# First raw-Bass version of a grouped convolution with context bias, int8 fake-quantised dense layer and residual, pipelined over five engines with hand-placed semaphores

A Trainium2 kernel in raw Bass, reviewed for correctness before it was run.

## The reference

~~~python
import numpy as np
import jax
import jax.numpy as jnp
def _softmax(x, axis=-1):
    return jax.nn.softmax(x, axis=axis)
def _gelu(x):
    return jax.nn.gelu(x, approximate=True)
def _silu(x):
    return jax.nn.silu(x)
def _sigmoid(x):
    return jax.nn.sigmoid(x)
def _layernorm(x, axis=-1, eps=1e-05):
    m = jnp.mean(x, axis=axis, keepdims=True)
    v = jnp.var(x, axis=axis, keepdims=True)
    return (x - m) / jnp.sqrt(v + eps)
def _scatter_add(tgt, idx, src, axis=0):
    return tgt.at[idx].add(src)
def _segment_sum(src, seg, n):
    return jax.ops.segment_sum(src, seg, n)
kernel_name = 'mk_adaln_ffn_d1_seqx_r4_39654d'
def setup_inputs(seed: int=0):
    np.random.seed(seed)
    _w = jnp.asarray
    def _rec_inputs():
        import jax
        import jax.numpy as jnp
        _rk = jax.random.key(seed)
        x = -0.000125 + 0.9999 * jax.random.normal(jax.random.fold_in(_rk, 1), (64, 64, 1024), jnp.float32)
        _lenS = 64 - jax.random.randint(jax.random.fold_in(_rk, 7), (64,), 0, max(1, 64 // 4) + 1, jnp.int32)
        _lenS2 = 64 - jax.random.randint(jax.random.fold_in(_rk, 8), (64,), 0, max(1, 64 // 4) + 1, jnp.int32)
        cond_128 = 0.0061147 + 1.02565 * jax.random.normal(jax.random.fold_in(_rk, 11), (64, 128), jnp.float32)
        fside_S_0 = -0.022604 + 0.987366 * jax.random.normal(jax.random.fold_in(_rk, 12), (64,), jnp.float32)
        return (x, cond_128, fside_S_0)
    x, cond_128, fside_S_0 = _rec_inputs()
    def _L0_cond_setup():
        import jax, jax.numpy as jnp
        import numpy as np
        from jax import lax
        N, C_IN, L = (32, 64, 1024)
        C_OUT, K, GROUPS = (64, 9, 4)
        C_DIM, PAD, STRIDE = (128, 4, 1)
        key = jax.random.key(seed)
        k1, k2, k3, k4, k5 = jax.random.split(key, 5)
        x = jax.random.normal(k1, (N, C_IN, L), dtype=jnp.float32)
        c = jax.random.normal(k2, (N, C_DIM), dtype=jnp.float32)
        weight = jax.random.normal(k3, (C_OUT, C_IN // GROUPS, K), dtype=jnp.float32)
        c_weight = jax.random.normal(k4, (C_OUT, C_DIM), dtype=jnp.float32)
        bias = jax.random.normal(k5, (C_OUT,), dtype=jnp.float32)
        return {'x': x, 'c': c, 'weight': weight, 'c_weight': c_weight, 'bias': bias}
    _L0_cond_all = _L0_cond_setup()
    _L0_cond_in = {k: v for k, v in _L0_cond_all.items() if k in ('weight', 'c_weight')}
    del _L0_cond_all
    def _L0_ffn_setup():
        import jax, jax.numpy as jnp
        import numpy as np
        def _fake_quant(x, bits, axis):
            bound = float(2 ** (bits - 1) - 1)
            absmax = jax.lax.stop_gradient(jnp.max(jnp.abs(x), axis=axis, keepdims=True))
            scale = absmax / bound
            scale = jnp.where(scale == 0.0, jnp.ones_like(scale), scale)
            s = x / scale
            clipped = jnp.clip(s, -bound, bound)
            rounded = clipped + jax.lax.stop_gradient(jnp.round(clipped) - clipped)
            return rounded * scale
        key = jax.random.key(seed)
        k1, k2, k3 = jax.random.split(key, 3)
        B, S, D, F = (4, 512, 1024, 1024)
        x = jax.random.normal(k1, (B, S, D), dtype=jnp.float32)
        kernel = jax.random.normal(k2, (D, F), dtype=jnp.float32) / np.sqrt(D)
        bias = jax.random.normal(k3, (F,), dtype=jnp.float32) * 0.01
        return {'x': x, 'kernel': kernel, 'bias': bias}
    _L0_ffn_all = _L0_ffn_setup()
    _L0_ffn_in = {k: v for k, v in _L0_ffn_all.items() if k in ('kernel', 'bias')}
    del _L0_ffn_all
    return {'x': x, 'cond_128': cond_128, 'fside_S_0': fside_S_0, 'L0_cond_weight': _L0_cond_in['weight'], 'L0_cond_c_weight': _L0_cond_in['c_weight'], 'L0_ffn_kernel': _L0_ffn_in['kernel'], 'L0_ffn_bias': _L0_ffn_in['bias']}
def reference(x, cond_128, fside_S_0, L0_cond_weight, L0_cond_c_weight, L0_ffn_kernel, L0_ffn_bias):
    import jax
    import jax.numpy as jnp
    def _L0_cond_ref(x, c, weight, c_weight, bias):
        import jax, jax.numpy as jnp
        import numpy as np
        from jax import lax
        N, C_IN, L = (32, 64, 1024)
        C_OUT, K, GROUPS = (64, 9, 4)
        C_DIM, PAD, STRIDE = (128, 4, 1)
        out = lax.conv_general_dilated(x, weight, window_strides=(STRIDE,), padding=[(PAD, PAD)], dimension_numbers=('NCH', 'OIH', 'NCH'), feature_group_count=GROUPS)
        ctx = jnp.einsum('nd,od->no', c, c_weight)
        out = out + ctx[:, :, None] + bias[None, :, None]
        return out
    def _L0_ffn_ref(x, kernel, bias):
        import jax, jax.numpy as jnp
        import numpy as np
        def _fake_quant(x, bits, axis):
            bound = float(2 ** (bits - 1) - 1)
            absmax = jax.lax.stop_gradient(jnp.max(jnp.abs(x), axis=axis, keepdims=True))
            scale = absmax / bound
            scale = jnp.where(scale == 0.0, jnp.ones_like(scale), scale)
            s = x / scale
            clipped = jnp.clip(s, -bound, bound)
            rounded = clipped + jax.lax.stop_gradient(jnp.round(clipped) - clipped)
            return rounded * scale
        xq = _fake_quant(x, bits=8, axis=-1)
        kq = _fake_quant(kernel, bits=8, axis=0)
        y = jnp.einsum('bsd,df->bsf', xq, kq)
        bq16 = _fake_quant(bias, bits=16, axis=-1)
        y = y + bq16[None, None, :]
        out = _fake_quant(y, bits=8, axis=-1)
        return out
    x = x + _L0_ffn_ref(_L0_cond_ref(x, cond_128, L0_cond_weight, L0_cond_c_weight, fside_S_0), L0_ffn_kernel, L0_ffn_bias)
    return x
_drawn_inputs = setup_inputs
def setup_inputs(seed=0):
    import zlib
    import numpy as np
    out = dict(_drawn_inputs(seed))
    spreads = {}
    factors = {'L0_ffn_bias': 52.705}
    for name, (base, spread) in spreads.items():
        noise = np.random.default_rng([zlib.crc32(name.encode()), seed]).standard_normal(out[name].shape)
        drawn = base * np.exp(spread * noise) if base else spread * noise
        out[name] = jnp.asarray(drawn.astype(out[name].dtype))
    for name, factor in factors.items():
        out[name] = (out[name] * factor).astype(out[name].dtype)
    return out
~~~

## The kernel

A first version; none has passed the check yet.

The kernel fuses a grouped 9-tap convolution, a conditioning bias, an 8-bit fake-quantised dense layer, output fake quantisation and the residual add over 32 tiles of 128 rows. The convolution runs as matmuls over host-made windows with float32r hi/lo splits, and the context enters the same PSUM bank through a selector matmul of three bf16 parts. Each engine runs its own software-pipelined step function with two-slot buffers: static steps at both ends, and a dynamic loop unrolled by two in the middle. The dense weights are quantised once during the prologue, borrowing the dense PSUM banks to turn and spread the per-column scales while the first tiles are already in flight.

~~~python
from contextlib import ExitStack
import concourse.bass as bass
from concourse import mybir
ALU = mybir.AluOpType
ACT = mybir.ActivationFunctionType
F32 = mybir.dt.float32
F32R = mybir.dt.float32r
BF16 = mybir.dt.bfloat16
I16 = mybir.dt.int16
AX_X = mybir.AxisListType.X
P = 128
N, C, L = 64, 64, 1024
GROUPS, TAPS, C_DIM = 4, 9, 128
CG = C // GROUPS
Q = P // CG
BLOCKS = L // Q
WIN = BLOCKS + 1
PAD = TAPS // 2
TILES = N * C // P
NG = 2 * GROUPS
F = 1024
HALF = 512
PARTS = 3
CK = PARTS * TILES
TINY = 2.0 ** -126
LAG = 4
UNROLL = 2
def build(nc, xw, xr, wt, cond_t, cw_t, cond_bias, ker, bias, out):
    with ExitStack() as ctx:
        def sb(name, shape, dt):
            return ctx.enter_context(nc.sbuf_tensor(name, shape, dt))
        def ps(name, shape):
            return ctx.enter_context(nc.psum_tensor(name, shape, F32))
        def sem(name):
            return ctx.enter_context(nc.semaphore(name))
        ident = sb("ident", [P, P], F32)
        zeros = sb("zeros", [P, P], F32)
        select = sb("select", [CK, TILES], BF16)
        w_raw = sb("w_raw", [P, 2, Q, GROUPS, CG], F32)
        w_hi = sb("w_hi", [P, 2, GROUPS, Q, CG], F32R)
        w_lo = sb("w_lo", [P, 2, GROUPS, Q, CG], F32R)
        condt = sb("condt", [C_DIM, N], F32)
        cond3 = sb("cond3", [C_DIM, 2, PARTS, TILES], F32)
        cwt = sb("cwt", [C_DIM, C], F32)
        cbias = sb("cbias", [CK, C], F32)
        ctx_f = sb("ctx_f", [CK, 2, C], F32)
        ctx_rest = sb("ctx_rest", [CK, 2, 2, C], F32)
        ctx_part = sb("ctx_part", [CK, PARTS, 2, C], BF16)
        ctx3 = sb("ctx3", [CK, 2, C], BF16)
        k_raw = sb("k_raw", [P, Q, F], F32)
        k_max = sb("k_max", [P, F], F32)
        k_maxt = sb("k_maxt", [P, Q], F32)
        k_scale = sb("k_scale", [P, Q], F32)
        k_inv = sb("k_inv", [P, Q], F32)
        k_scale_b = sb("k_scale_b", [P, F], F32)
        k_inv_b = sb("k_inv_b", [P, F], F32)
        k_int = sb("k_int", [P, 2, F], I16)
        kq = sb("kq", [P, Q, F], BF16)
        b_row = sb("b_row", [P, F], F32)
        b_stat = sb("b_stat", [P, 4], F32)
        b_int = sb("b_int", [P, F], I16)
        bq = sb("bq", [P, F], F32)
        xwin = sb("xwin", [P, 2, NG * WIN], F32)
        x_hi = sb("x_hi", [P, 2, NG * WIN], F32R)
        x_lo = sb("x_lo", [P, 2, NG * WIN], F32R)
        col_max = sb("col_max", [P, P], F32)
        row_max = sb("row_max", [P, 2], F32)
        row_scale = sb("row_scale", [P, 2], F32)
        row_inv = sb("row_inv", [P, 2], F32)
        inv_b = sb("inv_b", [P, P], F32)
        a_int = sb("a_int", [P, Q, P], I16)
        a_t = sb("a_t", [P, 2, Q, P], BF16)
        y = sb("y", [P, 2, F], F32)
        y_max = sb("y_max", [P, 2], F32)
        y_scale = sb("y_scale", [P, 2], F32)
        y_inv = sb("y_inv", [P, 2], F32)
        y_int = sb("y_int", [P, F], I16)
        xrow = sb("xrow", [P, 2, F], F32)
        o_sb = sb("o_sb", [P, 2, F], F32)
        conv_ps = ps("conv_ps", [P, 2, 2, HALF])
        dense_ps = ps("dense_ps", [P, 2, HALF])
        colt_ps = ps("colt_ps", [P, HALF])
        invb_ps = ps("invb_ps", [P, HALF])
        s = {name: sem(name) for name in (
            "w_in", "cond_in", "k_in", "b_in", "w_zero", "ident_zero", "ident_made", "select_made",
            "cond_made", "ctx_mm", "ctx_sum", "ctx_p1", "ctx_r1", "ctx_p2", "ctx_r2", "ctx_p3", "ctx_made",
            "w_hi_made", "w_made", "k_max_made", "k_turned", "k_maxt_made", "k_scale_made",
            "k_inv_made", "k_scale_spread", "k_scale_copied", "k_inv_spread", "k_inv_copied",
            "k_rounded", "k_made", "b_max_made", "b_scale_made", "b_inv_made", "b_rounded", "b_made",
            "hi_made", "lo_made", "conv_made", "col_max_made", "col_turned", "row_max_made",
            "row_scale_made", "row_inv_made", "inv_spread", "inv_copied", "a_rounded", "a_made",
            "dense_made", "scaled", "biased", "y_max_made", "y_scale_made", "y_inv_made",
            "y_rounded", "y_dequantised", "summed")}
        xwin_in = [sem("xwin_in0"), sem("xwin_in1")]
        xrow_in = [sem("xrow_in0"), sem("xrow_in1")]
        stored = [sem("stored0"), sem("stored1")]
        block = ctx.enter_context(nc.Block())
        def wait(eng, name, value):
            if isinstance(value, int) and value <= 0:
                return
            eng.wait_ge(s[name] if isinstance(name, str) else name, value)
        def steps(eng, step, first, last):
            lo = LAG + UNROLL
            hi = TILES - UNROLL
            for k in range(first, lo):
                step(k, k % UNROLL, k // UNROLL)
            with eng.Fori(lo // UNROLL, hi // UNROLL) as pair:
                for par in range(UNROLL):
                    step(pair * UNROLL + par, par, pair)
            for k in range(hi, last):
                step(k, k % UNROLL, k // UNROLL)
        def there(t):
            return not isinstance(t, int) or 0 <= t < TILES
        def transfers(pair, par, ahead):
            return pair + (par + ahead) // UNROLL + 1
        @block.sync
        def _(sp):
            for ns in range(2):
                sp.dma_start(xwin[:, ns, :], xw[ns]).then_inc(xwin_in[ns], 16)
            for part in range(4):
                sp.dma_start(k_raw[:, 2 * part:2 * part + 2, :],
                             ker.rearrange("(b q) f -> b q f", q=Q)[:, 2 * part:2 * part + 2, :]
                             ).then_inc(s["k_in"], 16)
            def step(k, par, pair):
                if there(k + 2):
                    wait(sp, "lo_made", k + 1)
                    sp.dma_start(xwin[:, par, :], xw[k + 2]).then_inc(xwin_in[par], 16)
                if there(k - 2):
                    wait(sp, "summed", k - 3)
                    sp.dma_start(xrow[:, par, :], xr[k - 2]).then_inc(xrow_in[par], 16)
                if there(k - 5):
                    wait(sp, "summed", k - 4)
                    sp.dma_start(out[k - 5], o_sb[:, 1 - par, :]).then_inc(stored[1 - par], 16)
            steps(sp, step, 0, TILES + LAG + 1)
            for par in range(2):
                sp.wait_ge(stored[par], 16 * (TILES // 2))
        @block.gpsimd
        def _(pool):
            pool.memset(w_raw[:], 0.0).then_inc(s["w_zero"], 1)
            pool.memset(zeros[:], 0.0).then_inc(s["ident_zero"], 1)
            pool.wait_ge(s["ident_zero"], 1)
            pool.affine_select(out=ident[:], in_=zeros[:], compare_op=ALU.not_equal, fill=1.0,
                               base=0, pattern=[[-1, P]], channel_multiplier=1
                               ).then_inc(s["ident_made"], 1)
            def step(k, par, pair):
                t = k + 1
                if there(t):
                    wait(pool, "hi_made", t + 1)
                    wait(pool, "conv_made", t - 1)
                    pool.tensor_tensor(x_lo[:, 1 - par, :], xwin[:, 1 - par, :],
                                       x_hi[:, 1 - par, :].bitcast(F32), ALU.subtract
                                       ).then_inc(s["lo_made"], 1)
                for t, h, p in ((k - 3, 1, 1 - par), (k - 2, 0, par)):
                    if h == 0 and there(k - 4):
                        wait(pool, "y_dequantised", k - 3)
                        wait(pool, xrow_in[par], 16 * transfers(pair, par, -4))
                        pool.tensor_tensor(o_sb[:, par, :], o_sb[:, par, :], xrow[:, par, :],
                                           ALU.add).then_inc(s["summed"], 1)
                    if there(t):
                        wait(pool, "b_made", 1)
                        wait(pool, "scaled", 2 * t + h + 1)
                        hs = slice(h * HALF, (h + 1) * HALF)
                        pool.tensor_tensor(y[:, p, hs], y[:, p, hs], bq[:, hs], ALU.add
                                           ).then_inc(s["biased"], 1)
            steps(pool, step, -1, TILES + LAG)
        @block.scalar
        def _(act):
            act.dma_start(condt[:], cond_t).then_inc(s["cond_in"], 16)
            act.dma_start(cwt[:], cw_t).then_inc(s["cond_in"], 16)
            act.dma_start(cbias[:], cond_bias.partition_broadcast(CK)).then_inc(s["cond_in"], 16)
            act.wait_ge(s["w_zero"], 1)
            for w in range(2 * Q):
                q0, q1 = max(0, w - TAPS + 1), min(Q - 1, w)
                k0 = TAPS - 1 - w + q0
                act.dma_start(w_raw[(w % Q) * CG:(w % Q + 1) * CG, w // Q, q0:q1 + 1],
                              wt[:, k0:k0 + q1 - q0 + 1]).then_inc(s["w_in"], 16)
            act.dma_start(b_row[:], bias.partition_broadcast(P)).then_inc(s["b_in"], 16)
            def hi_part(t, p, nth):
                wait(act, xwin_in[p], 16 * nth)
                wait(act, "conv_made", t - 1)
                act.copy(x_hi[:, p, :], xwin[:, p, :]).then_inc(s["hi_made"], 1)
            hi_part(0, 0, 1)
            act.wait_ge(s["w_in"], 16 * 2 * Q)
            for ch in range(2):
                act.copy(w_hi[:, ch], w_raw[:, ch].rearrange("p q g o -> p g q o")
                         ).then_inc(s["w_hi_made"], 1)
            hi_part(1, 1, 1)
            act.wait_ge(s["b_inv_made"], 1)
            act.activation(b_int[:], b_row[:], ACT.Copy, scale=b_stat[:, 2:3]
                           ).then_inc(s["b_rounded"], 1)
            act.wait_ge(s["b_rounded"], 1)
            act.activation(bq[:], b_int[:], ACT.Copy, scale=b_stat[:, 1:2]
                           ).then_inc(s["b_made"], 1)
            def step(k, par, pair):
                t = k + 1
                if there(t) and not (isinstance(t, int) and t < 2):
                    hi_part(t, 1 - par, transfers(pair, par, 1))
                t = k - 4
                if there(t):
                    wait(act, "y_inv_made", t + 1)
                    act.activation(y_int[:], y[:, par, :], ACT.Copy, scale=y_inv[:, par:par + 1]
                                   ).then_inc(s["y_rounded"], 1)
                    wait(act, stored[par], 16 * (transfers(pair, par, -4) - 1))
                    wait(act, "y_rounded", t + 1)
                    act.activation(o_sb[:, par, :], y_int[:], ACT.Copy,
                                   scale=y_scale[:, par:par + 1]).then_inc(s["y_dequantised"], 1)
                t = k - 1
                if there(t):
                    wait(act, "inv_spread", t + 1)
                    wait(act, "a_rounded", t)
                    act.copy(inv_b[:], invb_ps[:, 0:P]).then_inc(s["inv_copied"], 1)
                if isinstance(k, int) and k == 1:
                    act.wait_ge(s["k_scale_spread"], 1)
                    act.copy(k_scale_b[:], dense_ps[:].rearrange("p h f -> p (h f)")
                             ).then_inc(s["k_scale_copied"], 1)
                    act.wait_ge(s["k_inv_spread"], 1)
                    act.copy(k_inv_b[:], dense_ps[:].rearrange("p h f -> p (h f)")
                             ).then_inc(s["k_inv_copied"], 1)
            steps(act, step, 0, TILES + LAG)
        @block.tensor
        def _(pe):
            pe.wait_ge(s["cond_made"], 1)
            for ns in range(2):
                mm = pe.matmul(colt_ps[0:CK, ns * C:(ns + 1) * C],
                               cond3[:, ns].rearrange("d p t -> d (p t)"), cwt[:],
                               start=True, stop=True)
            mm.then_inc(s["ctx_mm"], 1)
            def conv(t, p):
                wait(pe, "lo_made", t + 1)
                wait(pe, "a_rounded", t - 1)
                for ns in range(2):
                    bank = conv_ps[:, p, ns, :]
                    pe.matmul(bank, select[:, bass.ds(t, 1)].to_broadcast([CK, P]),
                              ctx3[:, ns].rearrange("k (g o) -> k g o", g=GROUPS).unsqueeze(2)
                              .to_broadcast([CK, GROUPS, Q, CG]),
                              start=True, stop=False, skip_group_check=True)
                    for g in range(GROUPS):
                        for ch in range(2):
                            at = (ns * GROUPS + g) * WIN + ch
                            hi, lo = x_hi[:, p, at:at + BLOCKS], x_lo[:, p, at:at + BLOCKS]
                            for x, w in ((lo, w_hi), (hi, w_lo), (hi, w_hi)):
                                mm = pe.matmul(bank[:, g * P:(g + 1) * P], x,
                                               w[:, ch, g].rearrange("p q o -> p (q o)"),
                                               start=False, stop=False, skip_group_check=True)
                mm.then_inc(s["conv_made"], 1)
            def turn_max(t):
                wait(pe, "col_max_made", t + 1)
                wait(pe, "row_max_made", t)
                pe.transpose(colt_ps[:, 0:P], col_max[:], ident[:]).then_inc(s["col_turned"], 1)
            def spread_inv(t, p):
                wait(pe, "row_inv_made", t + 1)
                wait(pe, "inv_copied", t)
                pe.matmul(invb_ps[:, 0:P], row_inv[:, p:p + 1].to_broadcast([P, P]), ident[:],
                          start=True, stop=True).then_inc(s["inv_spread"], 1)
            def dense(t, p, h):
                if h == 0:
                    wait(pe, "a_made", t + 1)
                wait(pe, "scaled", 2 * t - 1 + h)
                for q in range(Q):
                    mm = pe.matmul(dense_ps[:, h, :], a_t[:, p, q, :],
                                   kq[:, q, h * HALF:(h + 1) * HALF],
                                   start=(q == 0), stop=(q == Q - 1))
                mm.then_inc(s["dense_made"], 1)
            def kernel_scales():
                pe.wait_ge(s["k_max_made"], 1)
                flat = dense_ps[:].rearrange("p h f -> p (h f)")
                for j in range(F // P):
                    mm = pe.transpose(flat[:, j * P:(j + 1) * P], k_max[:, j * P:(j + 1) * P],
                                      ident[:])
                mm.then_inc(s["k_turned"], 1)
                for src, ready, done in ((k_scale, "k_inv_made", "k_scale_spread"),
                                         (k_inv, "k_scale_copied", "k_inv_spread")):
                    pe.wait_ge(s[ready], 1)
                    for j in range(F // P):
                        mm = pe.matmul(flat[:, j * P:(j + 1) * P],
                                       src[:, j:j + 1].to_broadcast([P, P]), ident[:],
                                       start=True, stop=True)
                    mm.then_inc(s[done], 1)
                pe.wait_ge(s["k_inv_copied"], 1)
            pe.wait_ge(s["ident_made"], 1)
            pe.wait_ge(s["w_made"], 1)
            pe.wait_ge(s["ctx_made"], 1)
            def step(k, par, pair):
                if there(k):
                    conv(k, par)
                if isinstance(k, int) and k == 1:
                    kernel_scales()
                if there(k - 1):
                    turn_max(k - 1)
                    spread_inv(k - 1, 1 - par)
                if isinstance(k, int) and k == 2:
                    pe.wait_ge(s["k_made"], Q)
                if there(k - 2):
                    dense(k - 2, par, 0)
                    dense(k - 2, par, 1)
            steps(pe, step, 0, TILES + LAG)
        @block.vector
        def _(dve):
            dve.wait_ge(s["cond_in"], 48)
            dve.tensor_copy(cond3[:], condt[:].rearrange("d (t n) -> d n t", n=2).unsqueeze(2)
                            .to_broadcast([C_DIM, 2, PARTS, TILES])).then_inc(s["cond_made"], 1)
            dve.wait_ge(s["ident_made"], 1)
            for part in range(PARTS):
                rows = slice(part * TILES, (part + 1) * TILES)
                dve.tensor_copy(select[rows, :], ident[rows, rows]).then_inc(s["select_made"], 1)
            dve.wait_ge(s["ctx_mm"], 1)
            dve.tensor_tensor(ctx_f[:], colt_ps[0:CK, 0:2 * C].rearrange("k (n c) -> k n c", n=2),
                              cbias[:].unsqueeze(1).to_broadcast([CK, 2, C]), ALU.add
                              ).then_inc(s["ctx_sum"], 1)
            dve.wait_ge(s["ctx_sum"], 1)
            dve.tensor_copy(ctx_part[:, 0], ctx_f[:]).then_inc(s["ctx_p1"], 1)
            dve.wait_ge(s["ctx_p1"], 1)
            dve.tensor_tensor(ctx_rest[:, 0], ctx_f[:], ctx_part[:, 0], ALU.subtract
                              ).then_inc(s["ctx_r1"], 1)
            dve.wait_ge(s["ctx_r1"], 1)
            dve.tensor_copy(ctx_part[:, 1], ctx_rest[:, 0]).then_inc(s["ctx_p2"], 1)
            dve.wait_ge(s["ctx_p2"], 1)
            dve.tensor_tensor(ctx_rest[:, 1], ctx_rest[:, 0], ctx_part[:, 1], ALU.subtract
                              ).then_inc(s["ctx_r2"], 1)
            dve.wait_ge(s["ctx_r2"], 1)
            dve.tensor_copy(ctx_part[:, 2], ctx_rest[:, 1]).then_inc(s["ctx_p3"], 1)
            dve.wait_ge(s["ctx_p3"], 1)
            dve.wait_ge(s["select_made"], PARTS)
            for part in range(PARTS):
                rows = slice(part * TILES, (part + 1) * TILES)
                ins = dve.tensor_copy(ctx3[rows], ctx_part[rows, part])
            ins.then_inc(s["ctx_made"], 1)
            dve.wait_ge(s["w_hi_made"], 2)
            for ch in range(2):
                ins = dve.tensor_tensor(w_lo[:, ch], w_raw[:, ch].rearrange("p q g o -> p g q o"),
                                        w_hi[:, ch].bitcast(F32), ALU.subtract)
            ins.then_inc(s["w_made"], 1)
            dve.wait_ge(s["b_in"], 16)
            dve.tensor_reduce(b_stat[:, 0:1], b_row[:], AX_X, ALU.max, apply_absolute_value=True
                              ).then_inc(s["b_max_made"], 1)
            dve.wait_ge(s["b_max_made"], 1)
            dve.tensor_scalar(b_stat[:, 1:2], b_stat[:, 0:1], 1.0 / 32767, TINY, ALU.mult, ALU.max
                              ).then_inc(s["b_scale_made"], 1)
            dve.wait_ge(s["b_scale_made"], 1)
            dve.reciprocal(b_stat[:, 2:3], b_stat[:, 1:2]).then_inc(s["b_inv_made"], 1)
            def kernel_quant():
                dve.wait_ge(s["k_in"], 64)
                dve.tensor_reduce(k_max[:], k_raw[:].rearrange("p q f -> p f q"), AX_X, ALU.max,
                                  apply_absolute_value=True).then_inc(s["k_max_made"], 1)
                dve.wait_ge(s["k_turned"], 1)
                dve.tensor_reduce(k_maxt[:], dense_ps[:].rearrange("p h (j b) -> p (h j) b", b=P),
                                  AX_X, ALU.max).then_inc(s["k_maxt_made"], 1)
                dve.wait_ge(s["k_maxt_made"], 1)
                dve.tensor_scalar(k_scale[:], k_maxt[:], 1.0 / 127, TINY, ALU.mult, ALU.max
                                  ).then_inc(s["k_scale_made"], 1)
                dve.wait_ge(s["k_scale_made"], 1)
                dve.reciprocal(k_inv[:], k_scale[:]).then_inc(s["k_inv_made"], 1)
            def kernel_round():
                dve.wait_ge(s["k_inv_copied"], 1)
                for q in range(Q):
                    dve.tensor_tensor(k_int[:, q % 2], k_raw[:, q], k_inv_b[:], ALU.mult
                                      ).then_inc(s["k_rounded"], 1)
                    dve.wait_ge(s["k_rounded"], q + 1)
                    dve.tensor_copy(kq[:, q], k_int[:, q % 2]).then_inc(s["k_made"], 1)
            def step(k, par, pair):
                t = k - 1
                if there(t):
                    wait(dve, "conv_made", t + 1)
                    wait(dve, "col_turned", t)
                    for ns in range(2):
                        ins = dve.tensor_reduce(
                            col_max[:, ns * C:(ns + 1) * C].rearrange("b (g o) -> b g o", g=GROUPS),
                            conv_ps[:, 1 - par, ns, :].rearrange("b (g q o) -> b g o q", q=Q, o=CG),
                            AX_X, ALU.max, apply_absolute_value=True)
                    ins.then_inc(s["col_max_made"], 1)
                if there(k - 3):
                    scale_half(k - 3, 1 - par, 1)
                if there(t):
                    p = 1 - par
                    wait(dve, "col_turned", t + 1)
                    dve.tensor_reduce(row_max[:, p:p + 1], colt_ps[:, 0:P], AX_X, ALU.max
                                      ).then_inc(s["row_max_made"], 1)
                    wait(dve, "row_max_made", t + 1)
                    dve.tensor_scalar(row_scale[:, p:p + 1], row_max[:, p:p + 1], 1.0 / 127, TINY,
                                      ALU.mult, ALU.max).then_inc(s["row_scale_made"], 1)
                    wait(dve, "row_scale_made", t + 1)
                    wait(dve, "inv_spread", t - 1)
                    dve.reciprocal(row_inv[:, p:p + 1], row_scale[:, p:p + 1]
                                   ).then_inc(s["row_inv_made"], 1)
                if isinstance(k, int) and k == 2:
                    kernel_round()
                if there(t):
                    wait(dve, "inv_copied", t + 1)
                    inv = inv_b[:].rearrange("b (n g o) -> b n g o", n=2, g=GROUPS)
                    for ns in range(2):
                        ins = dve.tensor_tensor(
                            a_int[:].rearrange("b q (n g o) -> b n g q o", n=2, g=GROUPS)[:, ns],
                            conv_ps[:, 1 - par, ns, :].rearrange("b (g q o) -> b g q o", q=Q, o=CG),
                            inv[:, ns].unsqueeze(2).to_broadcast([P, GROUPS, Q, CG]), ALU.mult)
                    ins.then_inc(s["a_rounded"], 1)
                    wait(dve, "a_rounded", t + 1)
                    wait(dve, "dense_made", 2 * t - 2)
                    dve.tensor_copy(a_t[:, 1 - par], a_int[:]).then_inc(s["a_made"], 1)
                if there(k - 2):
                    scale_half(k - 2, par, 0)
                t = k - 3
                if there(t):
                    p = 1 - par
                    wait(dve, "biased", 2 * t + 2)
                    dve.tensor_reduce(y_max[:, p:p + 1], y[:, p, :], AX_X, ALU.max,
                                      apply_absolute_value=True).then_inc(s["y_max_made"], 1)
                    wait(dve, "y_max_made", t + 1)
                    wait(dve, "y_dequantised", t - 1)
                    dve.tensor_scalar(y_scale[:, p:p + 1], y_max[:, p:p + 1], 1.0 / 127, TINY,
                                      ALU.mult, ALU.max).then_inc(s["y_scale_made"], 1)
                    wait(dve, "y_scale_made", t + 1)
                    dve.reciprocal(y_inv[:, p:p + 1], y_scale[:, p:p + 1]
                                   ).then_inc(s["y_inv_made"], 1)
            def scale_half(t, p, h):
                wait(dve, "dense_made", 2 * t + h + 1)
                wait(dve, "y_rounded", t - 1)
                if isinstance(t, int) and t == 0:
                    dve.wait_ge(s["k_scale_copied"], 1)
                hs = slice(h * HALF, (h + 1) * HALF)
                dve.scalar_tensor_tensor(out=y[:, p, hs], in0=dense_ps[:, h, :],
                                         scalar=row_scale[:, p:p + 1], in1=k_scale_b[:, hs],
                                         op0=ALU.mult, op1=ALU.mult).then_inc(s["scaled"], 1)
            kernel_quant()
            steps(dve, step, 0, TILES + LAG)
def kernel(x, cond_128, fside_S_0, L0_cond_weight, L0_cond_c_weight, L0_ffn_kernel, L0_ffn_bias):
    import numpy as np
    import concourse.bacc as bacc
    from concourse.bass_utils import run_bass_kernel_spmd
    x = np.ascontiguousarray(x)
    padded = np.pad(x, ((0, 0), (0, 0), (PAD, PAD)))
    windows = padded.reshape(TILES, 2, GROUPS, CG, WIN, Q).transpose(0, 5, 3, 1, 2, 4)
    taps = np.asarray(L0_cond_weight).reshape(GROUPS, CG, CG, TAPS)[..., ::-1].transpose(2, 3, 0, 1)
    arrays = {
        "x_windows": windows.reshape(TILES, P, NG * WIN),
        "x_rows": x.reshape(TILES, P, L),
        "taps": taps,
        "cond_t": np.asarray(cond_128).T,
        "c_weight_t": np.asarray(L0_cond_c_weight).T,
        "cond_bias": np.asarray(fside_S_0),
        "ffn_kernel": np.asarray(L0_ffn_kernel),
        "ffn_bias": np.asarray(L0_ffn_bias),
    }
    arrays = {k: np.ascontiguousarray(v) for k, v in arrays.items()}
    nc = bacc.Bacc("TRN2", target_bir_lowering=False, num_devices=1)
    args = [nc.dram_tensor(k, v.shape, mybir.dt.from_np(v.dtype), kind="ExternalInput").ap()
            for k, v in arrays.items()]
    out = nc.dram_tensor("out", (TILES, P, F), F32, kind="ExternalOutput").ap()
    build(nc, *args, out)
    got = run_bass_kernel_spmd(nc, [arrays], core_ids=[0])
    return got.results[0]["out"].reshape(N, C, F)
~~~

## The check

The check is the build for the chip, then a run in the instruction-level simulator with its race detector on. The run must end, and the outputs must be finite and agree with the reference within bounds. The ways it can end:

A. it passes
B. a data race: two accesses to the same memory (SBUF, PSUM or DRAM) that nothing orders, a PSUM bank conflict among them
C. a semaphore race: a wait that different increments can meet, or an increment or clear that is not ordered with a wait and can change what the wait sees
D. deadlock or hang: instructions wait on each other for ever, whether the build finds the cycle, the simulator stops, or the run times out
E. NaN or inf turns up in an output or on the way
F. wrong values: finite, but they differ from the reference by more than the check allows
G. a read of memory that was never written or still holds another tile's data, or an access out of bounds
H. the build refuses the kernel: no space, an operand or instruction that the hardware rules do not allow, or a check of the builder such as low-precision accumulation
I. the chip stops the program with an error

## The review, before the run

**Engine order in the prologue (highest risk).** The one-off weight-scale work is spliced into numbered steps of in-order engine programs, so each splice must agree with its partner's order.

- On PE, step 1 runs `conv(1)`, then `kernel_scales()`, then `turn_max(0)` and `spread_inv(0)`.
- Inside `kernel_scales()`, the second pass `(k_inv, "k_scale_copied", "k_inv_spread")` waits for `k_scale_copied >= 1`. The function ends with `pe.wait_ge(s["k_inv_copied"], 1)`.
- On Act, step 1 runs `hi_part(2, ...)`, then the `t = k - 1` block with t = 0. That block executes `wait(act, "inv_spread", t + 1)`, which is `inv_spread >= 1`. Only after it does the `k == 1` block copy `k_scale_b` and increment `k_scale_copied`.

`inv_spread` is incremented only in `spread_inv`, and its first call follows `kernel_scales()`. `k_scale_copied` is incremented only in Act's `k == 1` block. So Act waits for PE's `spread_inv(0)`, while PE waits for a copy that Act places after that wait. The helper `wait` skips only values of zero or less, and this value is 1. At PE step 0 `there(-1)` is false, so no earlier `spread_inv` helps.

Both engines do reach this point:

- Act's `b_inv_made` wait is met, because DVE needs only `w_hi_made >= 2` and `b_in` before it.
- `hi_part(2)` needs `xwin_in[0] >= 32` and `conv_made >= 1`. SP reloads slot 0 after `lo_made >= 1`, and `conv(0)` runs.
- DVE's `kernel_quant` gets `k_turned`, and `k_inv_made` lets PE emit `k_scale_spread`.

Then PE holds at `k_scale_copied` = 0 and Act at `inv_spread` = 0. DVE stops in step 1 at `col_turned >= 1`. Pool stops at `hi_made >= 4` and SP at `lo_made >= 4`. Nothing can move.

**Steady-state counts, safe on paper.**
- `scaled` and `biased` advance as (0,0), (0,1), (1,0) and so on, matching the waits `2*t + h + 1` and `2*t + 2`.
- `transfers` gives 2, 2, 3 for tiles 2, 3, 4, the right load number per slot.
- Loop k runs 6 to 29, so `k + 2` is at most 31 and `k - 5` is at least 1. Each store semaphore ends at 256.

**Buffer reuse, safe.**
- `xwin` reloads after `lo_made >= k+1`, which follows `hi_made`.
- `conv_ps` slots are separate bank pairs, rewritten after `a_rounded >= t-1`.
- `y` waits for `y_rounded`, `o_sb` for `stored`, and `xrow` for `summed`.
- `inv_b` waits for `a_rounded`. `colt_ps` waits for `ctx_made`, then `row_max_made`.

**Races before the stop.** None found.
- The `w_raw` DMAs wait for `w_zero` and fill disjoint blocks; Act waits for all 256 counts.
- Same-engine read-after-write pairs in the context and bias chains each have their own semaphore.
- `dense_ps` passes from DVE's reduce to PE through `k_inv_made`.

**PSUM.** The banks are 4 + 2 + 1 + 1 = 8. The Trainium skill's PSUM page says a starting matmul clears written bits over the whole bank. Here one selector matmul opens all 512 columns and later group matmuls accumulate with `start=False`, so the sums survive. The scale transposes share banks but do not accumulate.

**Shapes and layout.** The window row is `q*16 + ci`, and tap index `TAPS-1-w+q` matches the reversed host taps. `a_int` is laid out (q, n, g, o), so each `a_t` slice contracts over b with `kq[:, q]`. SBUF totals roughly 150 KiB per partition.

**Numerics.** Reciprocal multiplication instead of division may move a rounding tie by one step. Three bf16 context parts and the hi/lo convolution keep other error small. No infinity is expected, since scales are floored at `TINY`.

**Build.** Float32r operands are written in that dtype by Act, Pool and DVE. The broadcast stationary operand and the dynamic `bass.ds(t, 1)` are the less common forms.

The least trusted place is Act's step 1, where the `inv_spread` wait precedes the weight-scale copies.

A 2%, B 2%, C 1%, D 89%, E 0.5%, F 1%, G 0.5%, H 3.5%, I 0.5%.

Forecast: D.

## The result

The version deadlocked.

~~~text
DeadlockException: Deadlock detected!
simulate(): machine quiescent with 46 timeline(s) still parked — deadlock:
  core 0 I-1376: parked on SemWait { wait: SyncWait { sync_type: semaphore, id: 139, ant_name: Some("col_turned"), wait_mode: sem_ge_imm, wait_value: Some(1), wait_reg: None }, receive_overhead_ns: 7 }
  core 0 I-1378: parked on DeviceAcquire { device: Engine { engine: DVE, component: WAIT_STAGE }, role: OTHER, parts: DeviceParts { mask: 65535, mode: 0 } }
  core 0 I-1380: parked on DeviceAcquire { device: Engine { engine: DVE, component: WAIT_STAGE }, role: OTHER, parts: DeviceParts { mask: 65535, mode: 0 } }
  core 0 I-1382: parked on DeviceAcquire { device: Engine { engine: DVE, component: WAIT_STAGE }, role: OTHER, parts: DeviceParts { mask: 65535, mode: 0 } }
  core 0 I-1383: parked on DeviceAcquire { device: Engine { engine: DVE, component: WAIT_STAGE }, role: OTHER, parts: DeviceParts { mask: 65535, mode: 0 } }
  core 0 I-1385: parked on DeviceAcquire { device: Engine { engine: DVE, component: WAIT_STAGE }, role: OTHER, parts: DeviceParts { mask: 65535, mode: 0 } }
  core 0 I-1387: parked on DeviceAcquire { device: Engine { engine: DVE, component: WAIT_STAGE }, role: OTHER, parts: DeviceParts { mask: 65535, mode: 0 } }
  core 0 I-179: parked on SemWait { wait: SyncWait { sync_type: semaphore, id: 135, ant_name: Some("hi_made"), wait_mode: sem_ge_imm, wait_value: Some(4), wait_reg: None }, receive_overhead_ns: 8 }
  core 0 I-366: parked on SemWait { wait: SyncWait { sync_type: semaphore, id: 143, ant_name: Some("inv_spread"), wait_mode: sem_ge_imm, wait_value: Some(1), wait_reg: None }, receive_overhead_ns: 8 }
  core 0 I-368: parked on DeviceAcquire { device: Engine { engine: Activation, component: WAIT_STAGE }, role: OTHER, parts: DeviceParts { mask: 65535, mode: 0 } }
  core 0 I-370: parked on DeviceAcquire { device: Engine { engine: Activation, component: WAIT_STAGE }, role: OTHER, parts: DeviceParts { mask: 65535, mode: 0 } }
  core 0 I-372: parked on DeviceAcquire { device: Engine { engine: Activation, component: WAIT_STAGE }, role: OTHER, parts: DeviceParts { mask: 65535, mode: 0 } }
  core 0 I-625: parked on DeviceAcquire { device: Engine { engine: PE, component: WAIT_STAGE }, role: OTHER, parts: DeviceParts { mask: 65535, mode: 0 } }
  core 0 I-625: parked on SemWait { wait: SyncWait { sync_type: semaphore, id: 125, ant_name: Some("k_scale_copied"), wait_mode: sem_ge_imm, wait_value: Some(1), wait_reg: None }, receive_overhead_ns: 29 }
[cut]
~~~

## The repair

A later version passed the same check. Against the failing version:

~~~diff
--- before.py
+++ after.py
@@ -74,7 +74,7 @@
         y_max = sb("y_max", [P, 2], F32)
         y_scale = sb("y_scale", [P, 2], F32)
         y_inv = sb("y_inv", [P, 2], F32)
-        y_int = sb("y_int", [P, F], I16)
+        y_int = sb("y_int", [P, 2, F], I16)
         xrow = sb("xrow", [P, 2, F], F32)
         o_sb = sb("o_sb", [P, 2, F], F32)
         conv_ps = ps("conv_ps", [P, 2, 2, HALF])
@@ -197,18 +197,14 @@
                     hi_part(t, 1 - par, transfers(pair, par, 1))
                 t = k - 4
                 if there(t):
+                    wait(act, "y_dequantised", t - 1)
                     wait(act, "y_inv_made", t + 1)
-                    act.activation(y_int[:], y[:, par, :], ACT.Copy, scale=y_inv[:, par:par + 1]
+                    act.activation(y_int[:, par], y[:, par, :], ACT.Copy, scale=y_inv[:, par:par + 1]
                                    ).then_inc(s["y_rounded"], 1)
                     wait(act, stored[par], 16 * (transfers(pair, par, -4) - 1))
                     wait(act, "y_rounded", t + 1)
-                    act.activation(o_sb[:, par, :], y_int[:], ACT.Copy,
+                    act.activation(o_sb[:, par, :], y_int[:, par], ACT.Copy,
                                    scale=y_scale[:, par:par + 1]).then_inc(s["y_dequantised"], 1)
-                t = k - 1
-                if there(t):
-                    wait(act, "inv_spread", t + 1)
-                    wait(act, "a_rounded", t)
-                    act.copy(inv_b[:], invb_ps[:, 0:P]).then_inc(s["inv_copied"], 1)
                 if isinstance(k, int) and k == 1:
                     act.wait_ge(s["k_scale_spread"], 1)
                     act.copy(k_scale_b[:], dense_ps[:].rearrange("p h f -> p (h f)")
@@ -216,6 +212,11 @@
                     act.wait_ge(s["k_inv_spread"], 1)
                     act.copy(k_inv_b[:], dense_ps[:].rearrange("p h f -> p (h f)")
                              ).then_inc(s["k_inv_copied"], 1)
+                t = k - 1
+                if there(t):
+                    wait(act, "inv_spread", t + 1)
+                    wait(act, "a_rounded", t)
+                    act.copy(inv_b[:], invb_ps[:, 0:P]).then_inc(s["inv_copied"], 1)
             steps(act, step, 0, TILES + LAG)
         @block.tensor
         def _(pe):
~~~

## Which parts matter

Each of these was run through the same check:

- only the part of the repair at lines 77 to 77 (from `y_int = sb("y_int", [P, F], I16)`) of the failing version: was refused by the build ("AssertionError: activation free size mismatch: AP[0] has 2048 elements per partition, AP[1] has 1024 elements per partition /   line 166, in build: @block.scalar /   line 219, in _: steps(act, step, 0, TILES + LAG)")
- only the part of the repair at lines 200 to 201 (from `wait(act, "y_inv_made", t + 1)`) of the failing version: was refused by the build ("AssertionError: activation free size mismatch: AP[0] has 1 elements per partition, AP[1] has 1024 elements per partition /   line 166, in build: @block.scalar /   line 220, in _: steps(act, step, 0, TILES + LAG)")
- only the part of the repair at lines 205 to 211 (from `act.activation(o_sb[:, par, :], y_int[:], ACT.Copy,`) of the failing version: was refused by the build ("AssertionError: activation free size mismatch: AP[0] has 1024 elements per partition, AP[1] has 1 elements per partition /   line 166, in build: @block.scalar /   line 214, in _: steps(act, step, 0, TILES + LAG)")
- the repair without its part at lines 77 to 77 (from `y_int = sb("y_int", [P, F], I16)`) of the failing version: was refused by the build ("AssertionError: activation free size mismatch: AP[0] has 1 elements per partition, AP[1] has 1024 elements per partition /   line 166, in build: @block.scalar /   line 220, in _: steps(act, step, 0, TILES + LAG)")
- the repair without its part at lines 200 to 201 (from `wait(act, "y_inv_made", t + 1)`) of the failing version: was refused by the build ("AssertionError: activation free size mismatch: AP[0] has 2048 elements per partition, AP[1] has 1024 elements per partition /   line 166, in build: @block.scalar /   line 219, in _: steps(act, step, 0, TILES + LAG)")
- the repair without its part at lines 205 to 211 (from `act.activation(o_sb[:, par, :], y_int[:], ACT.Copy,`) of the failing version: was refused by the build ("AssertionError: activation free size mismatch: AP[0] has 1024 elements per partition, AP[1] has 2048 elements per partition /   line 166, in build: @block.scalar /   line 225, in _: steps(act, step, 0, TILES + LAG)")

## Why

The fault is the order of two blocks inside Act's `step`, set against the order of PE's `step`.

**Act, step k = 1, in code order.**
1. `hi_part(2, ...)` is issued.
2. The block `t = k - 1` runs with t = 0. Its first line, `wait(act, "inv_spread", t + 1)`, is a wait for 1.
3. Only after that comes `if isinstance(k, int) and k == 1:`. It copies `k_scale_b` and increments `k_scale_copied`, then does the same for `k_inv_b` and `k_inv_copied`.

**PE, step k = 1, in code order.**
1. `conv(1)` is issued.
2. `kernel_scales()` runs. Its second pass, `(k_inv, "k_scale_copied", "k_inv_spread")`, waits for `k_scale_copied >= 1`.
3. Only after that come `turn_max(0)` and `spread_inv(0)`. The second holds the only kind of instruction that increments `inv_spread`.

PE's step 0 gives no earlier increment, because `there(-1)` is false. So Act sits at item 2 waiting for PE's item 3, and PE sits at item 2 waiting for Act's item 3.

The message shows both ends: I-366 is parked on `inv_spread` with value 1, and I-625 on `k_scale_copied` with value 1. The other printed semaphore waits follow from these.
- `col_turned` at 1 is DVE in step 1. It waits for `turn_max(0)`, which stands behind `kernel_scales()` on PE.
- `hi_made` at 4 is Pool in step 2 (t = 3). Act had issued only the copies for tiles 0, 1 and 2.

**What the repair does.** It moves the `inv_spread` / `inv_copied` block below the `k == 1` block. Act then serves both weight-scale copies first. PE leaves `kernel_scales()` and runs `turn_max(0)` and `spread_inv(0)`, and Act's wait is met. This removes the cycle; it does not silence the check. No semaphore, count or buffer of the weight-scale path changes.

**The other lines.** `y_int` gets two slots, its two uses are indexed by `par`, and `wait(act, "y_dequantised", t - 1)` is added. None of these touches `inv_spread` or `k_scale_copied`, and apart from the declaration of `y_int` they all belong to the block for t = k - 4, which does not run before k = 4. They have no part in this deadlock.

In the failing version, the write of `y_int` for tile t follows the read for tile t - 1 on the same engine. No wait in Act's code names that read. For the last two tiles, t = 30 and 31, the wait on `y_inv_made` reaches back through `y_scale` only to `y_dequantised >= t - 1`, which covers tile t - 2. With two slots, tile t - 2 is the one that matters.

**What the part runs decide.** All six were refused by the build with an activation free-size mismatch. They show only that the `y_int` shape and its two uses must change together. The part at lines 205 to 211 joins the second `y_int` use to the removal of the Act block, so the move was never tried alone.

The smallest repair the evidence supports is that move by itself (not run). The evidence does not settle whether the single `y_int` would then have drawn a race report, since the run stopped before `y_int` was ever written. That the deadlock is cured rests on the code order and on the full repair passing.

## On a chip

It would hang a chip too: each engine runs its own instruction stream in order, and each of the two semaphores is raised only by an instruction behind the other engine's wait. The Trainium skill's page on debugging hangs lists an unsatisfiable set of semaphore waits as a cause of a kernel-level hang; no chip run is shown.

## The review in hindsight

The review named the fault and the right letter. The step that decided it was laying out Act's step 1 and PE's step 1 in code order, then asking where each awaited semaphore is incremented: "So Act waits for PE's `spread_inv(0)`, while PE waits for a copy that Act places after that wait." It also closed the two escapes, the skip in `wait` for values of zero or less and an earlier `spread_inv` at step 0. The forecast stopping points for DVE and Pool match the printed waits.

One flaw and one gap remain, neither affecting the forecast. "DVE needs only `w_hi_made >= 2` and `b_in` before it" is too narrow: DVE also waits for `cond_in`, `ident_made`, `ctx_mm` and its own chain, all of which are met.

The buffer-reuse list marked safe also leaves out `y_int`, a single buffer that Act rewrites for each tile. The passing version gave it two slots and a wait; whether the single one fails the check was not run.

## What to carry to other kernels

When one-off setup work is spliced into a numbered step of several in-order engine programs, write out that step for each engine side by side. For every wait, find the instruction that raises the semaphore, and check that it does not stand behind a wait on something the waiter issues later. Correct counts do not help here: both waits in this kernel asked for the right value, and the order of two blocks alone stopped the machine.
